# First raw-Bass version of the pre-norm dense GAT layer: layernorm and weight setup, a column softmax-statistics pass, a scaled projection, and a second adjacency pass that accumulates the output

A Trainium2 kernel in raw Bass, reviewed for correctness before it was run.

## The reference

~~~python
import numpy as np
import jax
import jax.numpy as jnp
def _softmax(x, axis=-1):
    return jax.nn.softmax(x, axis=axis)
def _gelu(x):
    return jax.nn.gelu(x, approximate=True)
def _silu(x):
    return jax.nn.silu(x)
def _sigmoid(x):
    return jax.nn.sigmoid(x)
def _layernorm(x, axis=-1, eps=1e-5):
    m = jnp.mean(x, axis=axis, keepdims=True)
    v = jnp.var(x, axis=axis, keepdims=True)
    return (x - m) / jnp.sqrt(v + eps)
def _scatter_add(tgt, idx, src, axis=0):
    return tgt.at[idx].add(src)
def _segment_sum(src, seg, n):
    return jax.ops.segment_sum(src, seg, n)
kernel_name = 'mk_adj_preln_d1_adj_128_a03a24'
def setup_inputs(seed: int = 0):
    np.random.seed(seed)
    _w = jnp.asarray
    def _rec_inputs():
        import jax
        import jax.numpy as jnp
        _gk = jax.random.key(seed)
        x = -0.000929 + 1 * jax.random.normal(jax.random.fold_in(_gk, 1), (8192, 128), jnp.float32)
        _a = jax.random.bernoulli(jax.random.fold_in(_gk, 2), 0.000976562, (8192, 8192))
        _a = jnp.logical_or(_a, jnp.eye(8192, dtype=bool))
        _af = _a.astype(jnp.float32)
        _af = _af * jax.random.uniform(jax.random.fold_in(_gk, 3), (8192, 8192), jnp.float32, 0.05, 1e+09)
        adj = _af
        return x, adj
    x, adj = _rec_inputs()
    def _L0_gnn_setup():
        import jax, jax.numpy as jnp
        import numpy as np
        N, F_IN, F_OUT, H = (8192, 128, 128, 4)
        NEG = -1000000000.0
        key = jax.random.key(seed)
        k1, k2, k3, k4, k5 = jax.random.split(key, 5)
        x = jax.random.normal(k1, (N, F_IN), dtype=jnp.float32)
        edge = jax.random.uniform(k2, (N, N)) < 0.05
        mask = jnp.where(edge, 0.0, NEG).astype(jnp.float32)
        def xavier(k, shape, fan_in, fan_out):
            lim = float(np.sqrt(6.0 / (fan_in + fan_out)))
            return jax.random.uniform(k, shape, minval=-lim, maxval=lim, dtype=jnp.float32)
        W = xavier(k3, (H, F_IN, F_OUT), F_IN, F_OUT)
        a_src = xavier(k4, (H, F_OUT), F_OUT, 1)
        a_tgt = xavier(k5, (H, F_OUT), F_OUT, 1)
        return {'x': x, 'mask': mask, 'W': W, 'a_src': a_src, 'a_tgt': a_tgt}
    _L0_gnn_all = _L0_gnn_setup()
    _L0_gnn_in = {k: v for k, v in _L0_gnn_all.items() if k in ('W', 'a_src', 'a_tgt', )}
    del _L0_gnn_all
    return {
        "x": x,
        "adj": adj,
        "L0_gnn_W": _L0_gnn_in["W"],
        "L0_gnn_a_src": _L0_gnn_in["a_src"],
        "L0_gnn_a_tgt": _L0_gnn_in["a_tgt"],
    }
def reference(x, adj, L0_gnn_W, L0_gnn_a_src, L0_gnn_a_tgt):
    import jax
    import jax.numpy as jnp
    def _L0_gnn_ref(x, mask, W, a_src, a_tgt):
        import jax, jax.numpy as jnp
        import numpy as np
        N, F_IN, F_OUT, H = (8192, 128, 128, 4)
        NEG = -1000000000.0
        proj = jnp.einsum('nf,hfo->hno', x, W)
        s_src = jnp.einsum('hno,ho->hn', proj, a_src)
        s_tgt = jnp.einsum('hno,ho->hn', proj, a_tgt)
        scores = jax.nn.leaky_relu(s_src[:, :, None] + s_tgt[:, None, :], negative_slope=0.2)
        attn = jax.nn.softmax(mask[None, :, :] + scores, axis=1)
        vals = jnp.einsum('hij,hjo->hio', attn, proj)
        vals = vals + x[None, :, :]
        vals = jax.nn.elu(vals)
        return vals.mean(axis=0)
    h = jnp.maximum(_layernorm(x, axis=-1), 0.0)
    x = x + _L0_gnn_ref(h, adj, L0_gnn_W, L0_gnn_a_src, L0_gnn_a_tgt)
    return x
_drawn_inputs = setup_inputs
def setup_inputs(seed=0):
    import zlib
    import numpy as np
    out = dict(_drawn_inputs(seed))
    spreads = {}
    factors = {}
    for name, (base, spread) in spreads.items():
        noise = np.random.default_rng([zlib.crc32(name.encode()), seed]).standard_normal(out[name].shape)
        drawn = base * np.exp(spread * noise) if base else spread * noise
        out[name] = jnp.asarray(drawn.astype(out[name].dtype))
    for name, factor in factors.items():
        out[name] = (out[name] * factor).astype(out[name].dtype)
    return out
~~~

## The kernel

A first version; none has passed the check yet.

The kernel computes relu(layernorm(x)) once into SBUF and folds `a_src` and `a_tgt` into `wst`. It then walks the 8192×8192 adjacency twice in 128×1024 chunks turned on the PE. The first pass collects, for each column and head, the maximum and the sum of exponentials by chunk. The reciprocal sums are folded into the projection, and the second pass rebuilds the exponentials and accumulates all four heads in one PSUM bank before ELU, head mean and residual. Five hand-synchronised instruction streams use monotonic semaphores, with a running chunk number `n` that continues from the first pass into the second at `S1 = NT * NC`.

~~~python
from contextlib import ExitStack
import concourse.bass as bass
from concourse import mybir
P = 128
F32 = mybir.dt.float32
I32 = mybir.dt.int32
ALU = mybir.AluOpType
ACT = mybir.ActivationFunctionType
AX = mybir.AxisListType
EPS = 1e-5
SLOPE = 0.2
def gat_kernel(nc, x, adj, W, a_src, a_tgt, out):
    N, F = x.shape
    H, _, O = W.shape
    NT = N // P
    CH = 8
    NC = NT // CH
    assert F == P and O == P and H * O == 512 and NT % (2 * CH) == 0
    with ExitStack() as ctx:
        def sb(name, shape, dt=F32):
            return ctx.enter_context(nc.sbuf_tensor(name, shape, dt))
        def ps(name, shape, dt=F32):
            return ctx.enter_context(nc.psum_tensor(name, shape, dt))
        def sem(name):
            return ctx.enter_context(nc.semaphore(name))
        h = sb("h", [P, NT, F])
        w_sb = sb("w_sb", [P, H, O])
        wst = sb("wst", [P, 2 * H])
        ident = sb("ident", [P, P])
        ones = sb("ones", [P, P])
        mean = sb("mean", [P, NT])
        var = sb("var", [P, NT])
        half = sb("half", [P, NT])
        big = sb("big", [P, H * NT * P])
        flag = sb("flag", [1, 1], I32)
        a_bc = big[:, 0:2 * H * O].rearrange("p (k h o) -> p k h o", k=2, h=H)
        a_w = big[:, 2 * H * O:4 * H * O].rearrange("p (k h o) -> p k h o", k=2, h=H)
        stats = big[:, 4 * H * O:4 * H * O + NT * 6].rearrange("p (t c) -> p t c", c=6)
        x_t = x.rearrange("(t p) f -> p t f", p=P)
        out_t = out.rearrange("(t p) f -> p t f", p=P)
        adj_t = adj.rearrange("(t p) j -> p t j", p=P)
        s_x = sem("s_x_loaded")
        s_w = sem("s_weights_loaded")
        s_ones = sem("s_ones")
        s_ident = sem("s_ident")
        s_dve = sem("s_setup_vector")
        s_sqrt = sem("s_sqrt")
        with nc.Block() as block:
            @block.sync
            def _(sp):
                sp.dma_start(h[:, :, :], x_t).then_inc(s_x, 16)
                sp.dma_start(w_sb[:, :, :], W.rearrange("h f o -> f h o")).then_inc(s_w, 16)
                sp.dma_start(a_bc[:, 0, :, :], a_src.partition_broadcast(P)).then_inc(s_w, 16)
                sp.dma_start(a_bc[:, 1, :, :], a_tgt.partition_broadcast(P)).then_inc(s_w, 16)
            @block.gpsimd
            def _(pool):
                pool.memset(flag[:, :], 1)
                pool.memset(ones[:, :], 1.0).then_inc(s_ones, 1)
                pool.wait_ge(s_ones, 1)
                pool.affine_select(ident[:, :], ones[:, :], pattern=[[-1, P]], compare_op=ALU.is_equal,
                                   fill=0.0, base=0, channel_multiplier=1).then_inc(s_ident, 1)
            @block.scalar
            def _(act):
                act.wait_ge(s_dve, 5)
                act.activation(half[:, :], var[:, :], ACT.Sqrt).then_inc(s_sqrt, 1)
            @block.vector
            def _(dve):
                dve.wait_ge(s_w, 48)
                for k in range(2):
                    ins = dve.tensor_tensor(a_w[:, k], w_sb[:, :, :], a_bc[:, k], ALU.mult)
                ins.then_inc(s_dve, 1)
                dve.wait_ge(s_dve, 1)
                dve.tensor_reduce(wst[:, :], a_w.rearrange("p k h o -> p (k h) o"), AX.X, ALU.add)
                dve.wait_ge(s_x, 16)
                for t in range(NT):
                    ins = dve.bn_stats(stats[:, t, :], h[:, t, :])
                ins.then_inc(s_dve, 1)
                dve.wait_ge(s_dve, 2)
                me, qe, mo, qo = (stats[:, :, c] for c in (1, 2, 4, 5))
                dve.tensor_tensor(mean[:, :], me, mo, ALU.add)
                dve.tensor_tensor(half[:, :], me, mo, ALU.subtract)
                dve.tensor_tensor(var[:, :], qe, qo, ALU.add).then_inc(s_dve, 1)
                dve.wait_ge(s_dve, 3)
                dve.tensor_scalar(mean[:, :], mean[:, :], 0.5, None, ALU.mult)
                dve.tensor_scalar(var[:, :], var[:, :], 1.0 / F, EPS, ALU.mult, ALU.add)
                dve.scalar_tensor_tensor(half[:, :], half[:, :], 0.25, half[:, :], ALU.mult, ALU.mult).then_inc(s_dve, 1)
                dve.wait_ge(s_dve, 4)
                dve.tensor_tensor(var[:, :], var[:, :], half[:, :], ALU.add).then_inc(s_dve, 1)
                dve.wait_ge(s_sqrt, 1)
                dve.reciprocal(var[:, :], half[:, :]).then_inc(s_dve, 1)
                dve.wait_ge(s_dve, 6)
                for t in range(NT):
                    ins = dve.tensor_scalar(h[:, t, :], h[:, t, :], mean[:, t:t + 1], var[:, t:t + 1],
                                            ALU.subtract, ALU.mult)
                ins.then_inc(s_dve, 1)
                dve.wait_ge(s_dve, 7)
                dve.tensor_scalar(h[:, :, :], h[:, :, :], 0.0, None, ALU.max)
        dense_path(nc, ctx, dict(N=N, H=H, O=O, NT=NT, CH=CH, NC=NC), h, w_sb, wst, ident, big, flag,
                   x_t, out_t, adj_t)
def dense_path(nc, ctx, dims, h, w_sb, wst, ident, big, flag, x_t, out_t, adj_t):
    N, H, O, NT, CH, NC = (dims[k] for k in ("N", "H", "O", "NT", "CH", "NC"))
    def sb(name, shape, dt=F32):
        return ctx.enter_context(nc.sbuf_tensor(name, shape, dt))
    def ps(name, shape, dt=F32):
        return ctx.enter_context(nc.psum_tensor(name, shape, dt))
    def sem(name):
        return ctx.enter_context(nc.semaphore(name))
    src_all = big[:, :].rearrange("p (h t i) -> p h t i", h=H, t=NT)
    proj = big[:, :].rearrange("p (t h o) -> p t h o", t=NT, h=H)
    nat = [sb(f"nat{b}", [P, CH * P]) for b in range(2)]
    z = sb("z", [P, H, CH, P])
    hc = sb("hc", [P, P])
    hT = sb("hT", [P, P])
    w_bc = sb("w_bc", [P, H, P])
    src_row = sb("src_row", [P, H, P])
    st = sb("st", [P, NT, 2 * H])
    smax = sb("smax", [P, H])
    nsmax = sb("nsmax", [P, NC, H])
    csum = sb("csum", [P, NC, H])
    nmax = sb("nmax", [P, NT, H])
    rsum = sb("rsum", [P, NT, H])
    xrow = sb("xrow", [P, O])
    fin = sb("fin", [P, O])
    v = sb("v", [P, H, O])
    e = sb("e", [P, H, O])
    pT = [ps(f"pT{b}", [P, CH, P]) for b in range(2)]
    pW = ps("pW", [P, H, P])
    pH = ps("pH", [P, P])
    pO = ps("pO", [P, H, O])
    d_wbc = sem("d_wbc")
    d_hc = sem("d_hc_copied")
    d_hps = sem("d_h_turned")
    d_hT = sem("d_hT_copied")
    d_small = sem("d_small_products")
    d_small_out = sem("d_small_products_read")
    d_nat = [sem(f"d_nat{b}_landed") for b in range(2)]
    d_turn = sem("d_adj_turned")
    d_zfree = sem("d_z_free")
    d_u = sem("d_u")
    d_l = sem("d_lrelu")
    d_z = sem("d_z_masked")
    d_s = sem("d_z_shifted")
    d_u2 = sem("d_step_max")
    d_e = sem("d_exp")
    d_comb = sem("d_combine")
    d_combe = sem("d_combine_exp")
    d_v = sem("d_final_sum")
    d_ve = sem("d_final_exp")
    d_f = sem("d_final_steps")
    d_fin = sem("d_final_ready")
    d_x = sem("d_xrow_landed")
    d_out = sem("d_out_stored")
    S1 = NT * NC
    COMB = 5
    FINAL = 4
    def dense(eng, program):
        go = eng.value_load(flag[0:1, 0:1], min_val=0, max_val=1)
        with eng.If(go > 0):
            program(eng)
    def dense_sync(sp):
        with sp.Fori(0, NT) as j:
            with sp.Fori(0, NC // 2) as c:
                for b in range(2):
                    n = j * NC + c * 2 + b
                    sp.wait_ge(d_turn, n + 1)
                    sp.dma_start(nat[b][:, :].rearrange("p (c j) -> p c j", c=CH),
                                 adj_t[:, bass.ds((c * 2 + b) * CH, CH), bass.ds(j * P, P)]).then_inc(d_nat[b], 16)
        with sp.Fori(0, NT) as t:
            sp.wait_ge(d_fin, t + 1)
            sp.dma_start(xrow[:, :], x_t[:, t, :]).then_inc(d_x, 16)
            with sp.Fori(0, NC // 2) as g:
                for b in range(2):
                    n = t * NC + g * 2 + b + S1
                    sp.wait_ge(d_turn, n + 1)
                    sp.dma_start(nat[b][:, :], adj_t[:, t, bass.ds((g * 2 + b) * CH * P, CH * P)]).then_inc(d_nat[b], 16)
            sp.wait_ge(d_fin, t + 2)
            sp.dma_start(out_t[:, t, :], fin[:, :]).then_inc(d_out, 16)
            sp.wait_ge(d_out, (t + 1) * 16)
    def dense_tensor(pe):
        def turn_h(k):
            pe.wait_ge(d_hc, k + 1)
            pe.transpose(pH[:, :], hc[:, :], ident[:, :]).then_inc(d_hps, 1)
            pe.wait_ge(d_hT, k + 1)
        def spread_src():
            for hd in range(H):
                mm = pe.matmul(pW[:, hd, :], w_bc[:, hd, :], hT[:, :], start=True, stop=True, skip_group_check=True)
            return mm
        def turn_adj(n, b, cycle):
            pe.wait_ge(d_nat[b], (cycle + 1) * 16)
            pe.wait_ge(d_z, n + 1)
            for c in range(CH):
                mm = pe.transpose(pT[b][:, c, :], nat[b][:, c * P:(c + 1) * P], ident[:, :])
            mm.then_inc(d_turn, 1)
        pe.sem_inc(d_turn, 2)
        pe.wait_ge(d_wbc, 1)
        with pe.Fori(0, NT) as t:
            turn_h(t)
            spread_src()
            pe.matmul(pH[:, 0:2 * H], hT[:, :], wst[:, :], start=True, stop=True).then_inc(d_small, 1)
        with pe.Fori(0, NT) as j:
            with pe.Fori(0, NC // 2) as c:
                for b in range(2):
                    turn_adj(j * NC + c * 2 + b, b, j * (NC // 2) + c)
        with pe.Fori(0, NT) as t:
            turn_h(t + NT)
            pe.matmul(pW[:, :, :], hT[:, :], w_sb[:, :, :].rearrange("f h o -> f (h o)"),
                      start=True, stop=True).then_inc(d_small, 1)
        with pe.Fori(0, NT) as t:
            turn_h(t + 2 * NT)
            spread_src().then_inc(d_small, 1)
            pe.wait_ge(d_v, t + 1)
            for gg in range(NC // 2):
                for b in range(2):
                    g = gg * 2 + b
                    n = t * NC + g + S1
                    turn_adj(n, b, (t + NT) * (NC // 2) + gg)
                    pe.wait_ge(d_e, n + 1)
                    for c in range(CH):
                        for hd in range(H):
                            mm = pe.matmul(pO[:, hd, :], z[:, hd, c, :], proj[:, g * CH + c, hd, :],
                                           start=(g == 0 and c == 0 and hd == 0), stop=(g == NC - 1 and c == CH - 1),
                                           skip_group_check=True)
                    mm.then_inc(d_zfree, 1)
    def dense_scalar(act):
        def copy_h(k, t):
            act.copy(hc[:, :], h[:, t, :]).then_inc(d_hc, 1)
            act.wait_ge(d_hps, k + 1)
            act.copy(hT[:, :], pH[:, :]).then_inc(d_hT, 1)
            act.wait_ge(d_small, k + 1)
        with act.Fori(0, NT) as t:
            copy_h(t, t)
            act.copy(src_all[:, :, t, :], pW[:, :, :])
            act.copy(st[:, t, :], pH[:, 0:2 * H]).then_inc(d_small_out, 1)
        with act.Fori(0, NT) as j:
            with act.Fori(0, NC) as c:
                n = j * NC + c
                act.wait_ge(d_s, n + 1)
                for hd in range(H):
                    ins = act.activation(z[:, hd], z[:, hd], ACT.Exp, bias=nsmax[:, c, hd:hd + 1],
                                         accum_out=csum[:, c, hd:hd + 1])
                ins.then_inc(d_zfree, 1)
            act.wait_ge(d_comb, j * COMB + 2)
            act.activation(nsmax[:, :, :], nsmax[:, :, :], ACT.Exp).then_inc(d_combe, 1)
        with act.Fori(0, NT) as t:
            copy_h(t + NT, t)
            act.wait_ge(d_comb, NT * COMB + t + 1)
        with act.Fori(0, NT) as t:
            copy_h(t + 2 * NT, t)
            act.copy(src_row[:, :, :], pW[:, :, :]).then_inc(d_small_out, 1)
            with act.Fori(0, NC) as g:
                n = t * NC + g + S1
                act.wait_ge(d_s, n + 1)
                act.activation(z[:, :, :, :], z[:, :, :, :], ACT.Exp).then_inc(d_e, 1)
            act.wait_ge(d_v, t + 2)
            act.activation(e[:, :, :], v[:, :, :], ACT.Exp).then_inc(d_ve, 1)
    def dense_vector(dve):
        def scores(n, src, tgt, T):
            dve.wait_ge(d_zfree, n + 1)
            dve.tensor_tensor(z[:, :, :, :], src, tgt, ALU.add).then_inc(d_u, 1)
            dve.wait_ge(d_u, n + 1)
            dve.scalar_tensor_tensor(z[:, :, :, :], z[:, :, :, :], SLOPE, z[:, :, :, :],
                                     ALU.mult, ALU.max).then_inc(d_l, 1)
            dve.wait_ge(d_l, n + 1)
            dve.wait_ge(d_turn, n + 3)
            dve.tensor_tensor(z[:, :, :, :], z[:, :, :, :],
                              T[:, :, :].rearrange("p (g c) i -> p g c i", g=1).to_broadcast([P, H, CH, P]),
                              ALU.add).then_inc(d_z, 1)
            dve.wait_ge(d_z, n + 3)
        dve.sem_inc(d_z, 2)
        dve.sem_inc(d_zfree, 1)
        dve.sem_inc(d_v, 1)
        dve.sem_inc(d_fin, 1)
        for hd in range(H):
            ins = dve.tensor_copy(w_bc[:, hd, :], wst[:, hd:hd + 1].to_broadcast([P, P]))
        ins.then_inc(d_wbc, 1)
        dve.wait_ge(d_small_out, NT)
        with dve.Fori(0, NT) as j:
            with dve.Fori(0, NC // 2) as cc:
                for b in range(2):
                    c = cc * 2 + b
                    n = j * NC + c
                    scores(n, src_all[:, :, bass.ds(c * CH, CH), :],
                           st[:, j, H:2 * H].unsqueeze(2).unsqueeze(3).to_broadcast([P, H, CH, P]), pT[b])
                    dve.tensor_reduce(smax[:, :], z[:, :, :, :].rearrange("p h c i -> p h (c i)"), AX.X,
                                      ALU.max).then_inc(d_u2, 1)
                    dve.wait_ge(d_u2, n + 1)
                    dve.tensor_scalar(nsmax[:, c, :], smax[:, :], -1.0, None, ALU.mult).then_inc(d_s, 1)
            dve.wait_ge(d_zfree, j * NC + NC + 1)
            dve.tensor_reduce(nmax[:, j, :], nsmax[:, :, :].rearrange("p c h -> p h c"), AX.X,
                              ALU.min).then_inc(d_comb, 1)
            dve.wait_ge(d_comb, j * COMB + 1)
            dve.scalar_tensor_tensor(nsmax[:, :, :], nsmax[:, :, :], -1.0,
                                     nmax[:, j, :].unsqueeze(1).to_broadcast([P, NC, H]),
                                     ALU.mult, ALU.add).then_inc(d_comb, 1)
            dve.wait_ge(d_combe, j + 1)
            dve.tensor_tensor(csum[:, :, :], csum[:, :, :], nsmax[:, :, :], ALU.mult).then_inc(d_comb, 1)
            dve.wait_ge(d_comb, j * COMB + 3)
            dve.tensor_reduce(rsum[:, j, :], csum[:, :, :].rearrange("p c h -> p h c"), AX.X,
                              ALU.add).then_inc(d_comb, 1)
            dve.wait_ge(d_comb, j * COMB + 4)
            dve.reciprocal(rsum[:, j, :], rsum[:, j, :]).then_inc(d_comb, 1)
        dve.wait_ge(d_comb, NT * COMB)
        with dve.Fori(0, NT) as t:
            dve.wait_ge(d_small, t + NT + 1)
            dve.tensor_tensor(proj[:, t], pW[:, :, :], rsum[:, t, :].unsqueeze(2).to_broadcast([P, H, O]),
                              ALU.mult).then_inc(d_comb, 1)
        with dve.Fori(0, NT) as t:
            dve.wait_ge(d_small_out, t + NT + 1)
            with dve.Fori(0, NC // 2) as gg:
                for b in range(2):
                    n = t * NC + gg * 2 + b + S1
                    tiles = bass.ds((gg * 2 + b) * CH, CH)
                    scores(n, src_row[:, :, :].unsqueeze(2).to_broadcast([P, H, CH, P]),
                           st[:, tiles, H:2 * H].rearrange("p c h -> p h c").unsqueeze(3).to_broadcast([P, H, CH, P]),
                           pT[b])
                    dve.tensor_tensor(z[:, :, :, :], z[:, :, :, :],
                                      nmax[:, tiles, :].rearrange("p c h -> p h c").unsqueeze(3).to_broadcast([P, H, CH, P]),
                                      ALU.add).then_inc(d_s, 1)
            dve.wait_ge(d_zfree, (t + 1) * NC + S1 + 1)
            dve.tensor_tensor(v[:, :, :], pO[:, :, :], h[:, t, :].unsqueeze(1).to_broadcast([P, H, O]),
                              ALU.add).then_inc(d_v, 1)
            dve.wait_ge(d_ve, t + 1)
            dve.tensor_scalar(e[:, :, :], e[:, :, :], 1.0, -1.0, ALU.min, ALU.add).then_inc(d_f, 1)
            dve.wait_ge(d_f, t * FINAL + 1)
            dve.tensor_tensor(v[:, :, :], v[:, :, :], e[:, :, :], ALU.max).then_inc(d_f, 1)
            dve.wait_ge(d_f, t * FINAL + 2)
            dve.tensor_tensor(v[:, 0:2, :], v[:, 0:2, :], v[:, 2:4, :], ALU.add).then_inc(d_f, 1)
            dve.wait_ge(d_f, t * FINAL + 3)
            dve.tensor_tensor(v[:, 0, :], v[:, 0, :], v[:, 1, :], ALU.add).then_inc(d_f, 1)
            dve.wait_ge(d_f, t * FINAL + 4)
            dve.wait_ge(d_x, (t + 1) * 16)
            dve.scalar_tensor_tensor(fin[:, :], v[:, 0, :], 1.0 / H, xrow[:, :], ALU.mult, ALU.add).then_inc(d_fin, 1)
    with nc.Block() as block:
        @block.sync
        def _(sp):
            dense(sp, dense_sync)
        @block.tensor
        def _(pe):
            dense(pe, dense_tensor)
        @block.scalar
        def _(act):
            dense(act, dense_scalar)
        @block.vector
        def _(dve):
            dense(dve, dense_vector)
_INS = ["x", "adj", "L0_gnn_W", "L0_gnn_a_src", "L0_gnn_a_tgt"]
def kernel(**inputs):
    import numpy as np
    import concourse.bacc as bacc
    from concourse.bass_utils import run_bass_kernel_spmd
    nc = bacc.Bacc("TRN2", target_bir_lowering=False, num_devices=1)
    arrays, args = {}, []
    for name in _INS:
        a = np.ascontiguousarray(inputs[name])
        arrays[f"in_{name}"] = a
        args.append(nc.dram_tensor(f"in_{name}", a.shape, mybir.dt.from_np(a.dtype), kind="ExternalInput").ap())
    shape = inputs["x"].shape
    args.append(nc.dram_tensor("out", shape, F32, kind="ExternalOutput").ap())
    gat_kernel(nc, *args)
    r = run_bass_kernel_spmd(nc, [arrays], core_ids=[0])
    return r.results[0]["out"]
~~~

## The check

The check is the build for the chip, then a run in the instruction-level simulator with its race detector on. The run must end, and the outputs must be finite and agree with the reference within bounds. The ways it can end:

A. it passes
B. a data race: two accesses to the same memory (SBUF, PSUM or DRAM) that nothing orders, a PSUM bank conflict among them
C. a semaphore race: a wait that different increments can meet, or an increment or clear that is not ordered with a wait and can change what the wait sees
D. deadlock or hang: instructions wait on each other for ever, whether the build finds the cycle, the simulator stops, or the run times out
E. NaN or inf turns up in an output or on the way
F. wrong values: finite, but they differ from the reference by more than the check allows
G. a read of memory that was never written or still holds another tile's data, or an access out of bounds
H. the build refuses the kernel: no space, an operand or instruction that the hardware rules do not allow, or a check of the builder such as low-precision accumulation
I. the chip stops the program with an error

## The review, before the run

Sizes: NT = 64, CH = 8, NC = 8, so S1 = 512 chunks per pass and 1024 in all.

**Semaphores that run through both passes**
- `d_turn`: starts at 2 and gains one per turn. SP waits for n+1 (turn n-2 done) and DVE for n+3 (turn n done). Correct in both passes.
- `d_z`: starts at 2. PE's n+1 covers the last read of `pT[b]`. Correct.
- `d_zfree`: starts at 1. ACT adds 512 in pass one and PE continues in pass two. `dve.wait_ge(d_zfree, n + 1)` needs 513 at n = 512, which is what it holds.
- `d_u`, `d_l`, `d_s`: incremented once per chunk in both passes and waited with the global n. Correct.
- `d_nat[b]`: one DMA in flight per semaphore. Pass two uses cycle `(t + NT) * (NC // 2) + gg`, continuing from 256. Correct.
- `d_e`: this is the place that deserves the least trust. Its only increment is in ACT's last loop, `act.activation(z[:, :, :, :], z[:, :, :, :], ACT.Exp).then_inc(d_e, 1)`. The pass-one exponentials increment `d_zfree` instead, and none of the initial `sem_inc` calls touches `d_e`.
- PE nevertheless waits `pe.wait_ge(d_e, n + 1)` with `n = t * NC + g + S1`. The first wait is for 513, while the first exponential brings `d_e` to 1.

The cycle at the first chunk of the last loop, step by step:
- PE holds at `d_e >= 513`, so its matmuls never issue and `d_zfree` stays at 513.
- DVE's next `scores` has n = 513 and waits for `d_zfree >= 514`, so `d_s` stops at 513.
- ACT's next exponential waits for `d_s >= 514`, so `d_e` stops at 1.
- SP has at most two loads ahead and waits on `d_turn` from PE.

No engine can move. Even all 512 increments of the last loop would not reach 513.

**Per-phase semaphores**
- `d_hc`, `d_hps`, `d_hT`, `d_small`: 3×64 increments against k = t, t+NT, t+2NT. Correct.
- `d_comb`: five per j, then one per t. ACT's `NT * COMB + t + 1` agrees.
- `d_v` and `d_fin` start at 1, and `d_x` and `d_out` rise by 16 per row. The offsets are right. `fin` is protected because SP waits on `d_out` before the next `xrow` load.

**Buffers**
- `big` holds setup scratch, then `src_all`, then `proj`. Each change comes after the last reader: the block boundary, then `d_comb >= NT * COMB`.
- `hc`, `hT`, `pH`, `pW` and `src_row` are rewritten only after a wait that covers their readers.
- DVE read-after-write cases have a semaphore wait between them.
- `ident`, `flag` and the final `h` rely on the end of the first Block ordering all engines. No line shown proves that.

**PSUM and space**
- `pO` uses one start for four heads in one bank. The Trainium skill's PSUM page allows this: the first start clears the whole bank's bits, and the other heads' first matmuls overwrite. It needs `pO` to start on a bank boundary after the 512-byte `pH`, which rests on the allocator.
- SBUF comes to about 207,000 bytes per partition, below the roughly 208 KiB the skill's SBUF page gives as usable.

**Shapes and numerics**
- Turned chunks give `[j, c, i]`, which suits both passes. Broadcast operands fit three free dimensions.
- `pe.matmul(pW[:, :, :], ...)` has a 3-D output against a 2-D moving operand. The counts agree, but a builder check is possible.
- Both passes form z by the same operations in the same order, so the subtraction is consistent at 1e9 and the largest exponent is exactly 0.
- The variance from even and odd halves is right if `bn_stats` gives count times variance.
- The ELU form max(v, min(exp v, 1) − 1) is right.

Chances: A 2%, B 4%, C 2%, D 82%, E 1%, F 2%, G 1%, H 5%, I 1%.

Forecast: D

## The result

The version deadlocked.

~~~text
DeadlockException: Deadlock detected!
simulate(): machine quiescent with 41 timeline(s) still parked — deadlock:
  core 0 I-1014: parked on SemWait { wait: SyncWait { sync_type: semaphore, id: 119, ant_name: Some("d_z_shifted"), wait_mode: sem_ge_reg, wait_value: None, wait_reg: Some("Activation_tmp_1011") }, receive_overhead_ns: 8 }
  core 0 I-1015: parked on DeviceAcquire { device: Engine { engine: Activation, component: WAIT_STAGE }, role: OTHER, parts: DeviceParts { mask: 65535, mode: 0 } }
  core 0 I-1328: parked on SemWait { wait: SyncWait { sync_type: semaphore, id: 96, ant_name: Some("barrier_Pool_Activation_PE_DVE_SP_gather"), wait_mode: sem_ge_imm, wait_value: Some(4), wait_reg: None }, receive_overhead_ns: 8 }
  core 0 I-1338: parked on SemWait { wait: SyncWait { sync_type: semaphore, id: 114, ant_name: Some("d_adj_turned"), wait_mode: sem_ge_reg, wait_value: None, wait_reg: Some("SP_tmp_332") }, receive_overhead_ns: 0 }
  core 0 I-1378: parked on SemWait { wait: SyncWait { sync_type: semaphore, id: 115, ant_name: Some("d_z_free"), wait_mode: sem_ge_reg, wait_value: None, wait_reg: Some("DVE_tmp_1238") }, receive_overhead_ns: 11 }
  core 0 I-495: parked on DeviceAcquire { device: Engine { engine: PE, component: WAIT_STAGE }, role: OTHER, parts: DeviceParts { mask: 65535, mode: 0 } }
  core 0 I-495: parked on SemWait { wait: SyncWait { sync_type: semaphore, id: 121, ant_name: Some("d_exp"), wait_mode: sem_ge_reg, wait_value: None, wait_reg: Some("PE_tmp_483") }, receive_overhead_ns: 29 }
  core 0 I-496: parked on DeviceAcquire { device: Engine { engine: PE, component: WAIT_STAGE }, role: OTHER, parts: DeviceParts { mask: 65535, mode: 0 } }
  core 0 I-497: parked on DeviceAcquire { device: Engine { engine: PE, component: WAIT_STAGE }, role: OTHER, parts: DeviceParts { mask: 65535, mode: 0 } }
  core 0 I-498: parked on DeviceAcquire { device: Engine { engine: PE, component: WAIT_STAGE }, role: OTHER, parts: DeviceParts { mask: 65535, mode: 0 } }
  core 0 I-499: parked on DeviceAcquire { device: Engine { engine: PE, component: WAIT_STAGE }, role: OTHER, parts: DeviceParts { mask: 65535, mode: 0 } }
  core 0 I-500: parked on DeviceAcquire { device: Engine { engine: PE, component: WAIT_STAGE }, role: OTHER, parts: DeviceParts { mask: 65535, mode: 0 } }
  core 0 I-501: parked on DeviceAcquire { device: Engine { engine: PE, component: WAIT_STAGE }, role: OTHER, parts: DeviceParts { mask: 65535, mode: 0 } }
  core 0 I-502: parked on DeviceAcquire { device: Engine { engine: PE, component: WAIT_STAGE }, role: OTHER, parts: DeviceParts { mask: 65535, mode: 0 } }
[cut]
~~~

## The repair

A later version passed the same check. Against the failing version:

~~~diff
--- before.py
+++ after.py
@@ -151,13 +151,14 @@
     d_x = sem("d_xrow_landed")
     d_out = sem("d_out_stored")
     S1 = NT * NC
-    COMB = 5
+    COMB = 4
     FINAL = 4
     def dense(eng, program):
         go = eng.value_load(flag[0:1, 0:1], min_val=0, max_val=1)
         with eng.If(go > 0):
             program(eng)
     def dense_sync(sp):
+        sp.sem_inc(d_out, 16)
         with sp.Fori(0, NT) as j:
             with sp.Fori(0, NC // 2) as c:
                 for b in range(2):
@@ -175,7 +176,7 @@
                     sp.dma_start(nat[b][:, :], adj_t[:, t, bass.ds((g * 2 + b) * CH * P, CH * P)]).then_inc(d_nat[b], 16)
             sp.wait_ge(d_fin, t + 2)
             sp.dma_start(out_t[:, t, :], fin[:, :]).then_inc(d_out, 16)
-            sp.wait_ge(d_out, (t + 1) * 16)
+        sp.wait_ge(d_out, (NT + 1) * 16)
     def dense_tensor(pe):
         def turn_h(k):
             pe.wait_ge(d_hc, k + 1)
@@ -214,7 +215,7 @@
                     g = gg * 2 + b
                     n = t * NC + g + S1
                     turn_adj(n, b, (t + NT) * (NC // 2) + gg)
-                    pe.wait_ge(d_e, n + 1)
+                    pe.wait_ge(d_e, t * NC + g + 1)
                     for c in range(CH):
                         for hd in range(H):
                             mm = pe.matmul(pO[:, hd, :], z[:, hd, c, :], proj[:, g * CH + c, hd, :],
@@ -243,7 +244,7 @@
             act.activation(nsmax[:, :, :], nsmax[:, :, :], ACT.Exp).then_inc(d_combe, 1)
         with act.Fori(0, NT) as t:
             copy_h(t + NT, t)
-            act.wait_ge(d_comb, NT * COMB + t + 1)
+            act.wait_ge(d_comb, NT * COMB + t + 2)
         with act.Fori(0, NT) as t:
             copy_h(t + 2 * NT, t)
             act.copy(src_row[:, :, :], pW[:, :, :]).then_inc(d_small_out, 1)
@@ -297,19 +298,19 @@
             dve.wait_ge(d_comb, j * COMB + 3)
             dve.tensor_reduce(rsum[:, j, :], csum[:, :, :].rearrange("p c h -> p h c"), AX.X,
                               ALU.add).then_inc(d_comb, 1)
-            dve.wait_ge(d_comb, j * COMB + 4)
-            dve.reciprocal(rsum[:, j, :], rsum[:, j, :]).then_inc(d_comb, 1)
         dve.wait_ge(d_comb, NT * COMB)
+        dve.reciprocal(rsum[:, :, :], rsum[:, :, :]).then_inc(d_comb, 1)
+        dve.wait_ge(d_comb, NT * COMB + 1)
         with dve.Fori(0, NT) as t:
             dve.wait_ge(d_small, t + NT + 1)
             dve.tensor_tensor(proj[:, t], pW[:, :, :], rsum[:, t, :].unsqueeze(2).to_broadcast([P, H, O]),
                               ALU.mult).then_inc(d_comb, 1)
         with dve.Fori(0, NT) as t:
             dve.wait_ge(d_small_out, t + NT + 1)
-            with dve.Fori(0, NC // 2) as gg:
+            for gg in range(NC // 2):
                 for b in range(2):
                     n = t * NC + gg * 2 + b + S1
-                    tiles = bass.ds((gg * 2 + b) * CH, CH)
+                    tiles = slice((gg * 2 + b) * CH, (gg * 2 + b + 1) * CH)
                     scores(n, src_row[:, :, :].unsqueeze(2).to_broadcast([P, H, CH, P]),
                            st[:, tiles, H:2 * H].rearrange("p c h -> p h c").unsqueeze(3).to_broadcast([P, H, CH, P]),
                            pT[b])
@@ -329,6 +330,7 @@
             dve.tensor_tensor(v[:, 0, :], v[:, 0, :], v[:, 1, :], ALU.add).then_inc(d_f, 1)
             dve.wait_ge(d_f, t * FINAL + 4)
             dve.wait_ge(d_x, (t + 1) * 16)
+            dve.wait_ge(d_out, (t + 1) * 16)
             dve.scalar_tensor_tensor(fin[:, :], v[:, 0, :], 1.0 / H, xrow[:, :], ALU.mult, ALU.add).then_inc(d_fin, 1)
     with nc.Block() as block:
         @block.sync
~~~

## Which parts matter

Each of these was run through the same check:

- the repair without its part at lines 309 to 332 (from `with dve.Fori(0, NC // 2) as gg:`) of the failing version: passed the check
- only the part of the repair at lines 154 to 154 (from `COMB = 5`) of the failing version: failed with a data race ("RaceCondition: Single-core race (core 0) / READ(nmax) without proper synchronization with prior op WRITE(nmax) which is DVE instruction #230, but this READ is only synchronized with DVE instructions through #229. / Prior Instruction I-1137 : DVE TensorReduce out=[dt.float32@nmax_set:R[DVE_tmp_1142][[256, 128], [1, 4]]] in=[dt.float32@nsmax_set:[[32, 128], [1, 4], [4, 8]]] op=AluOpType.min axis=AxisListType.X  update:S[d_combine]++1")
- the repair without its part at lines 246 to 246 (from `act.wait_ge(d_comb, NT * COMB + t + 1)`) of the failing version: failed with a data race ("PsumBankConflict: PSUM bank conflict (core 0): PE WRITE(pW) and the earlier DVE READ(pW) both use PSUM bank 4, partitions 0-31, and nothing orders them: the earlier instruction is DVE instruction #2962 and engine PE is only synchronized with DVE instructions through #2961. Two engines may not access one 2048-byte PSUM bank within the same 32-partition quadrant at the same time, reads included and whether or not their bytes overlap (here partitions 0-127 on DVE and 0-127 on PE): the bank is one single-ported RAM per partition and the hardware does not arb")
- the repair without its part at lines 300 to 303 (from `dve.wait_ge(d_comb, j * COMB + 4)`) of the failing version: failed with a data race ("RaceCondition: Single-core race (core 0) / READ(nmax) without proper synchronization with prior op WRITE(nmax) which is DVE instruction #230, but this READ is only synchronized with DVE instructions through #229. / Prior Instruction I-1152 : DVE TensorReduce out=[dt.float32@nmax_set:R[DVE_tmp_1157][[256, 128], [1, 4]]] in=[dt.float32@nsmax_set:[[32, 128], [1, 4], [4, 8]]] op=AluOpType.min axis=AxisListType.X  update:S[d_combine]++1")
- only the part of the repair at lines 161 to 161 (from `with sp.Fori(0, NT) as j:`) of the failing version: deadlocked, as before
- only the part of the repair at lines 178 to 217 (from `sp.wait_ge(d_out, (t + 1) * 16)`) of the failing version: deadlocked, as before

## Why

**The fault.** One line waits on a count that its semaphore never reaches. PE's last loop computes `n = t * NC + g + S1` and then runs `pe.wait_ge(d_e, n + 1)`. `S1 = NT * NC` is 64 · 8 = 512, so the first of these waits asks for 513.

`d_e` has a single source of increments: `act.activation(z[:, :, :, :], z[:, :, :, :], ACT.Exp).then_inc(d_e, 1)` in ACT's last loop. The first-pass exponentials increment `d_zfree` instead, and no `sem_inc` raises `d_e`. Over the whole kernel it can gain 512, and PE wants 513 before its first accumulating matmul. The offset `S1` suits `d_turn`, `d_z`, `d_zfree`, `d_s`, `d_u` and `d_l`, which count through both passes. It does not suit `d_e`.

**How the stop comes about, at the first chunk of the last loop (t = 0, n = 512):**
- PE turns chunk 512, taking `d_turn` to 2 + 513 = 515. It then holds at `d_e >= 513`. The matmuls whose last one carries `mm.then_inc(d_zfree, 1)` come after that wait.
- DVE finishes chunk 512, since `d_zfree` already stands at 513, and `d_s` becomes 513. Its next `scores` opens with a wait for `d_zfree >= 514`, ahead of the next `d_s` increment.
- ACT passes `d_s >= 513`, runs one exponential and sets `d_e` to 1. It then waits for `d_s >= 514`, ahead of the next `d_e` increment.
- SP has loaded chunks 513 and 514 and waits for `d_turn >= 516` before chunk 515.

The message agrees: PE is parked on `d_exp`, DVE on `d_z_free`, ACT on `d_z_shifted` and SP on `d_adj_turned`. For these four it prints registers rather than wait values, so the numbers come from the count above. The remaining named wait in the printed part is on a gather barrier across all five engines, which is consistent with streams that never reach the end of the block.

**The repair.** `pe.wait_ge(d_e, t * NC + g + 1)` asks for 1 to 512, which matches the increments trip by trip. It still makes each group of matmuls wait for its own exponential, so it cures the fault and does not merely silence the check.

**The other lines:**
- Lines 154, 246 and 300–303 move the reciprocal out of the loop and adjust the `d_comb` counts. They belong together. `COMB = 4` alone, or the repair without 300–303, races on `nmax`; the repair without 246 gives a PSUM conflict on `pW`. In the failing version, five increments per trip agreed with `COMB = 5`.
- Line 161 and the change at line 178 rework `d_out`. Line 161 alone still deadlocks, since the `d_e` wait is untouched.
- Lines 309–332 are not needed for this check: the repair without them passed. That part also holds `dve.wait_ge(d_out, (t + 1) * 16)`, a semaphore wait that covers the store's read of `fin` once SP no longer waits on `d_out` inside its loop.

**What the runs leave open.** The part at 178–217 holds the `d_e` line and yet deadlocked alone. It also brings `sp.wait_ge(d_out, (NT + 1) * 16)`, which needs 1040, while without line 161's `sem_inc` only 64 · 16 = 1024 arrive. That explains a deadlock by count, but no message of that run is printed. No run isolates the `d_e` line. By count, the smallest repair is that line alone, with the rest of the failing version kept (not run).

## On a chip

The kernel would hang on a chip as well, because no engine ever supplies the 513th increment of `d_e` and timing cannot change that. This rests on the code and on the Trainium skill's page on debugging hangs, which lists an unsatisfiable set of semaphore waits as a cause of kernel hangs; no chip run is shown.

## The review in hindsight

The forecast was right, and for the right line. The deciding step was to list the increments of each semaphore instead of trusting the shared number `n`: "Its only increment is in ACT's last loop", set against a first wait of 513. The review then followed all four streams to their stops, and the tool's parked waits on `d_exp`, `d_z_free`, `d_z_shifted` and `d_adj_turned` are those stops. It also saw that the count could never be met: "Even all 512 increments of the last loop would not reach 513."

Its verdict that the `d_comb` counts agree fits the runs, where changing `COMB` alone, or leaving out one of its partners, produced new races. The SP stop was left without numbers; they are `d_turn` at 515 against a wait for 516. Its possible builder check on the 3-D `pW` output did not materialise: the failing build reached the simulator, and the passing version keeps that matmul.

## What to carry to other kernels

When one running number indexes several semaphores across two phases, list for each semaphore which phases increment it. Check that a phase offset in a wait is matched by increments that the semaphore receives before that phase. Compare the first wait value with the total number of increments the semaphore can ever receive: 513 against 512 settles it before any run. When the increments per trip change, change every wait that uses that count together; here, such a change applied in part produced a race on `nmax` and a PSUM conflict on `pW`.
